# A change to a kernel

A Trainium2 kernel in raw Bass. Each change is traced through the code before it is run; then its result is given, and at the end why.

## The inputs

From the reference program:

~~~python
kernel_name = 'mk_hybrid_d2_jaxref_r4_56f1ab'
~~~

The reference program's inputs, by name, type and shape:

~~~text
L0_attn_a_x: float32 [1, 4096, 256]
L0_attn_a_W_qkv: float32 [768, 256]
L0_attn_a_W_o: float32 [256, 256]
L0_attn_b_W_Q: float32 [256, 256]
L0_attn_b_W_K: float32 [256, 256]
L0_attn_b_W_V: float32 [256, 256]
L0_attn_b_W_O: float32 [256, 256]
L0_ffn_W_exp: float32 [256, 1024]
L0_ffn_b_exp: float32 [1024]
L0_ffn_up_weights: float32 [10, 512, 2, 2]
L0_ffn_up_bias: float32 [1024]
L0_ffn_down_weights: float32 [10, 512, 2, 2]
L0_ffn_W_con: float32 [1024, 256]
L0_ffn_b_con: float32 [256]
L0_ffn_down_bias: float32 [256]
L1_attn_a_Wq: float32 [256, 1024]
L1_attn_a_Wk: float32 [256, 1024]
L1_attn_a_Wv: float32 [256, 1024]
L1_attn_a_Wo: float32 [1024, 256]
L1_attn_a_bo: float32 [256]
L1_attn_b_Wq: float32 [256, 256]
L1_attn_b_bq: float32 [256]
L1_attn_b_Wdown: float32 [256, 64]
L1_attn_b_bdown: float32 [64]
L1_attn_b_Wup: float32 [64, 512]
L1_attn_b_bup: float32 [512]
L1_attn_b_Wout: float32 [256, 256]
L1_attn_b_bout: float32 [256]
L1_ffn_w_gate: int32 [768, 256]
L1_ffn_w_up: int32 [768, 256]
L1_ffn_w_down: int32 [256, 768]
~~~

## The kernel

This version passes the check below. Parts that the changes do not touch are left out, as marked.

~~~python
from contextlib import ExitStack
import concourse.bass as bass
from concourse import mybir
F32 = mybir.dt.float32
BF16 = mybir.dt.bfloat16
I32 = mybir.dt.int32
ACT = mybir.ActivationFunctionType
ALU = mybir.AluOpType
AX = mybir.AxisListType
P = 128
BANK = 512
S = 4096
D = 256
DK = D // P
H = 16
HD = D // H
TILES = S // P
CHUNK = 512
# ... lines 19 to 26 left out
class Head:
    def __init__(self, turn, r):
        self.turn, self.r = turn, r
    def at(self, per_head, c):
        return self.turn * (3 * per_head) + (self.r * per_head + c)
# ... lines 32 to 41 left out
    def slot(self):
        return self.r % 3
def each_head(eng, body, turns, rest):
    with eng.Fori(0, turns) as turn:
# ... lines 46 to 49 left out
def begin_at_one(sp, *semaphores):
    for s in semaphores:
        sp.sem_inc(s, 1)
# ... lines 53 to 65 left out
def attention(nc, sem, tag, q_parts, k_parts, v_cols_dram, heads_out, consts, beside=None):
# ... lines 67 to 73 left out
    FS, NS, NE = 3, 3, 8
    COPIES = (max(i for i, tiles in enumerate(rounds) if any(t[1] < 4 for t in tiles)), R - 1)
    LOADED = 7 * DMA
    with ExitStack() as ctx:
        def sb(name, shape, dt):
            return ctx.enter_context(nc.sbuf_tensor(f"{tag}_{name}", shape, dt))
        def ps(name, shape):
            return ctx.enter_context(nc.psum_tensor(f"{tag}_{name}", shape, F32))
# ... lines 82 to 107 left out
        def _(sp):
            def load(h):
                q, k, n, full = q_rows[:, h.slot, :], k_rows[:, h.slot, :], h.index, loaded[h.slot]
# ... lines 111 to 116 left out
                sp.dma_start(v_cols[:, h.slot], v_cols_dram[n]).then_inc(full, DMA)
            def store_shift(h):
                sp.wait_ge(first_read, h.past(J, J))
                for row, part in ((ROWS, shift_hi), (ROWS + 1, shift_lo)):
                    sp.dma_start(q_rows[row:row + 1, h.slot, :].rearrange("o (t q) -> o t q", t=TILES),
# ... lines 122 to 136 left out
            sp.sem_inc(acc_read, 2)
# ... lines 138 to 144 left out
            for r in range(4):
                step(Head(4, r), 12 + r + 2 < H, 12 + r + 1 == H)
            for s in range(2):
                sp.wait_ge(out_stored[s], 1 + H * 4 * DMA)
        @block.gpsimd
        def _(pool):
            for slot in range(3):
                pool.memset(k_rows[ROWS:ROWS + 2, slot, :], 1.0).then_inc(constants_set, 1)
# ... lines 153 to 158 left out
        def _(pe):
            def first_job(h, j):
                qt, k0, width, diagonal, _ = jobs[j]
                pe.wait_ge(first_read, h.past(J, max(0, j - FS + 1)))
                done = pe.matmul(first_ps[:, j % FS, 0:width], q_rows[0:ROWS, h.slot, qt * P:(qt + 1) * P],
                                 k_rows[0:ROWS, h.slot, k0:k0 + width], start=True, stop=diagonal is None)
# ... lines 165 to 171 left out
            def scores(h, t):
                kt, c, start, masked = rounds[t // 4][t % 4]
                slot, q0 = t % NS, c * BANK
                pe.wait_ge(exp_ready, h.at(T, t + 1))
                done = pe.matmul(second_ps[:, slot, start:BANK], k_rows[0:ROWS + 2, h.slot, kt * P:(kt + 1) * P],
                                 q_rows[0:ROWS + 2, h.slot, q0 + start:q0 + BANK], start=True, stop=not masked)
                if masked:
                    done = pe.matmul(second_ps[:, slot, start:start + P], ident_bf[:, :], mask_second[:, :],
                                     start=False, stop=True)
                done.then_inc(second_ready, 1)
            def times_v(h, g):
                for p, (kt, c, start, _) in enumerate(rounds[g]):
# ... lines 184 to 186 left out
                    pe.matmul(acc_ps[32 * p:32 * p + VW, c // 4, start:BANK], v_cols[:, h.slot, kt, :],
# ... lines 188 to 197 left out
            def step(h, last):
                n, j = h.next(1), len(jobs) + 1 if last else 0
                if not last:
                    pe.wait_ge(loaded[n.slot], n.filled(LOADED))
# ... lines 202 to 226 left out
        def _(act):
            def exponentials(h, g):
# ... lines 229 to 233 left out
            def step(h, last):
                for g in range(R):
                    if g + 1 < R:
                        exponentials(h, g + 1)
                    elif not last:
                        exponentials(h.next(1), 0)
                    if g in COPIES:
                        copy_out(h, g)
            def copy_out(h, g):
# ... lines 243 to 245 left out
                nc.scalar.copy(out_t[:, s, :], acc_ps[:, s, :]).then_inc(acc_read, 1)
            act.sem_inc(exp_ready, NS)
            act.sem_inc(pv_done, NE)
            exponentials(Head(0, 0), 0)
# ... lines 250 to 284 left out
        self.turn, self.r = turn, parity
    def at(self, per_chunk, c):
        return self.turn * (2 * per_chunk) + (self.r * per_chunk + c)
# ... lines 288 to 297 left out
def each_chunk(eng, ahead, work, before=None):
# ... lines 299 to 305 left out
    with eng.Fori(0, CHUNKS // 2 - 1) as turn:
# ... lines 307 to 310 left out
def two_ahead(eng, load, work):
    load(Chunk(0, 0))
    load(Chunk(0, 1))
    with eng.Fori(0, CHUNKS // 2 - 1) as turn:
# ... lines 315 to 320 left out
class Stage:
    def __init__(self, nc, sem, ctx, tag):
        self.nc, self.ctx, self.tag, self.new_sem = nc, ctx, tag, sem
    def sb(self, name, shape, dt=F32):
        return self.ctx.enter_context(self.nc.sbuf_tensor(f"{self.tag}_{name}", shape, dt))
    def ps(self, name, shape):
        return self.ctx.enter_context(self.nc.psum_tensor(f"{self.tag}_{name}", shape, F32))
# ... lines 328 to 331 left out
class Normed:
    def __init__(self, st, x, ident):
        self.st, self.nc, self.x, self.ident = st, st.nc, by_chunk(x), ident
# ... lines 335 to 362 left out
    def normalise(self, dve, n):
        self.measure(dve, n)
        self.apply(dve, n)
    def measure(self, dve, n):
# ... lines 367 to 371 left out
        dve.sem_inc(self.passed, 1)
# ... lines 373 to 377 left out
    def apply(self, dve, n):
# ... lines 379 to 381 left out
        for t in range(TPC):
            self.nc.vector.tensor_scalar(self.normed[:, t, :], raw[:, t, :], self.moments[:, t, 0:1],
                                         self.inverse[:, t:t + 1], ALU.subtract, ALU.mult).then_inc(self.normed_ready, 1)
    def turn(self, pe, n):
        pe.wait_ge(self.normed_ready, n.past(TPC, TPC))
        pe.wait_ge(self.xt_ready, n.past(DK, 0))
        for k in range(DK):
            for t in range(TPC):
                done = pe.transpose(self.turned_ps[:, k, t * P:(t + 1) * P], self.normed[:, t, k * P:(k + 1) * P],
                                    self.ident[:, :])
            done.then_inc(self.turned_ready, 1)
    def copy(self, act, n):
        for k in range(DK):
            act.wait_ge(self.turned_ready, n.past(DK, k + 1))
            self.nc.scalar.copy(self.xt[:, n.parity, k, :], self.turned_ps[:, k, :]).then_inc(self.xt_ready, 1)
def turn_weights(nc, sem, tag, ident, matrices):
    pieces = []
    for src, dst, factor in matrices:
        rows, cols = src.shape
# ... lines 401 to 404 left out
    with ExitStack() as ctx:
        st = Stage(nc, sem, ctx, tag)
# ... lines 407 to 423 left out
        def _(dve):
            for i, (_, _, factor) in enumerate(pieces):
                if factor is not None:
# ... lines 427 to 429 left out
                    nc.vector.tensor_scalar(raw[i % N][:, :], raw_int[i % N][:, :], factor, None,
                                            ALU.mult).then_inc(dequantised, 1)
# ... lines 432 to 445 left out
        def _(act):
            for i, (_, dst, _) in enumerate(pieces):
# ... lines 448 to 450 left out
                nc.scalar.copy(turned[:, i % N].rearrange("p k r -> p (k r)"),
# ... lines 452 to 456 left out
def swapped_columns(nc, eng, dst, src, done):
    a, b = (t.rearrange("p (g two) -> p g two", two=2) for t in (src, dst))
    for half in range(2):
        eng.tensor_copy(b[:, :, half], a[:, :, 1 - half]).then_inc(done, 1)
def project(nc, sem, tag, x, ident, q_parts, k_parts, v_cols_dram, weights, rotary=None):
    with ExitStack() as ctx:
        st = Stage(nc, sem, ctx, tag)
        front = Normed(st, x, ident)
# ... lines 465 to 475 left out
        v_tiles = st.sb("v_tiles", [P, H, TPC, VW])
        pair_ps = st.ps("pair_ps", [P, 2, 2, BANK])
        v_ps = st.ps("v_ps", [P, 2, BANK])
# ... lines 479 to 493 left out
        def _(sp):
# ... lines 495 to 506 left out
            def work(n, ahead_next):
# ... lines 508 to 511 left out
                for u, (kind, m) in enumerate(UNITS):
                    b = u % 2
                    sp.wait_ge(cut_done[b], n.past(2, u // 2 + 1))
                    sp.sem_inc(passed[2], 1)
# ... lines 516 to 526 left out
        def cut(eng, n, u):
            b = u % 2
            step = cut_step[b]
            if partner_w:
                eng.wait_ge(pair_read, n.at(4, u + 3))
                eng.tensor_tensor(value[:, b], rot_a[:, b], rot_b[:, b], ALU.add).then_inc(step, 1)
                eng.wait_ge(step, n.at(2 * CUT, CUT * (u // 2) + 1))
            else:
                eng.wait_ge(pair_read, n.at(4, u + 3))
            eng.wait_ge(parts_stored[b], n.past(2 * DMA, u // 2 * DMA))
            base = 1 if partner_w else 0
            eng.sem_inc(passed[b], 1)
            eng.tensor_copy(parts[:, b, 0], value[:, b]).then_inc(step, 1)
            eng.wait_ge(step, n.at(2 * CUT, CUT * (u // 2) + base + 1))
            eng.tensor_tensor(rest[:, b], value[:, b], parts[:, b, 0], ALU.subtract).then_inc(step, 1)
            eng.wait_ge(step, n.at(2 * CUT, CUT * (u // 2) + base + 2))
            eng.sem_inc(passed[b], 1)
            eng.tensor_copy(parts[:, b, 1], rest[:, b]).then_inc(step, 1 if partner_w else 2)
            eng.wait_ge(step, n.at(2 * CUT, CUT * (u // 2) + CUT))
            eng.tensor_tensor(parts[:, b, 2], rest[:, b], parts[:, b, 1], ALU.subtract).then_inc(cut_done[b], 1)
# ... lines 547 to 559 left out
        def _(pe):
# ... lines 561 to 563 left out
            def work(n, ahead_next):
                xt = front.xt[:, n.parity]
                pe.wait_ge(front.xt_ready, n.past(DK, DK))
                for i in range(2):
                    pe.wait_ge(v_read, n.at(2, i + 1))
                    for j in range(2):
                        t = 2 * i + j
                        for k in range(DK):
                            done = pe.matmul(v_ps[:, i, j * D:(j + 1) * D], xt[:, k, t * P:(t + 1) * P], wv[:, k, :],
# ... lines 573 to 589 left out
        def _(act):
            act.wait_ge(v_tiles_set, 2)
            act.sem_inc(pair_read, 2)
            act.sem_inc(v_read, 2)
            def work(n, ahead_next):
                act.wait_ge(v_stored, n.past(DMA, 0))
                for i in range(2):
                    act.wait_ge(v_ready, n.at(2, i + 1))
                    nc.scalar.copy(v_tiles[:, :, 2 * i:2 * i + 2, 0:HD].rearrange("p h t c -> p t h c"),
                                   v_ps[:, i, :].rearrange("p (t h c) -> p t h c", t=2, h=H)).then_inc(v_read, 1)
                if not partner_w:
                    for u in range(4):
# ... lines 602 to 606 left out
                        nc.scalar.copy(value[:, b], pair_ps[:, b, 0, :]).then_inc(pair_read, 1)
                else:
                    ahead_next()
            each_chunk(act, lambda n: front.copy(act, n), work)
        @block.vector
        def _(dve):
# ... lines 613 to 617 left out
            def work(n, ahead_next):
                for u, (kind, m) in enumerate(UNITS):
                    b = u % 2
                    if partner_w:
# ... lines 622 to 625 left out
                        for i, rot in enumerate((rot_a, rot_b)):
                            table = cos_sin[:, n.parity, i, :]
                            done = nc.vector.tensor_tensor(rot[:, b], pair_ps[:, b, i, :], table, ALU.mult)
# ... lines 629 to 635 left out
def merge_heads(nc, sem, tag, x, x_out, heads_out, w_out):
    with ExitStack() as ctx:
        st = Stage(nc, sem, ctx, tag)
        w = st.sb("w", [P, DK, D])
        spread = st.sb("spread", [H, DK, P])
        raw = st.sb("raw", [P, 2, TPC, D])
        rows = st.sb("rows", [P, 2, DK, CHUNK])
        sums = st.sb("sums", [H, 2, CHUNK])
        over = st.sb("over", [H, CHUNK])
# ... lines 645 to 656 left out
        def _(sp):
            begin_at_one(sp, scaled_ready, spread_ready, y_added, *y_stored)
            sp.dma_start(w[:, :, :], w_out.rearrange("(k p) n -> p k n", p=P)).then_inc(w_loaded, DMA)
            def load(n):
# ... lines 661 to 663 left out
                for m in range(DK):
                    sp.dma_start(rows[:, n.parity, m, :], cut[m * H // 2:(m + 1) * H // 2, 0:HD, :]).then_inc(full, DMA)
# ... lines 666 to 708 left out
        def _(dve):
            def ahead(n):
# ... lines 711 to 713 left out
                for m in range(DK):
                    dve.wait_ge(spread_ready, n.past(DK, m + 1))
                    nc.vector.tensor_tensor(scaled[:, n.parity, m, :], over_ps[:, m, :], rows[:, n.parity, m, :],
                                            ALU.mult).then_inc(scaled_ready, 1)
# ... lines 718 to 726 left out
def feed_forward(nc, sem, tag, x, x_out, ident, hidden, w_in, w_gate, w_down, in_bias=None, out_biases=()):
    M = hidden // P
    gated = w_gate is not None
    with ExitStack() as ctx:
        st = Stage(nc, sem, ctx, tag)
        front = Normed(st, x, ident)
# ... lines 733 to 814 left out
        def _(act):
            act.wait_ge(w_loaded, W_LOADS)
            act.sem_inc(act_ready, 2)
# ... lines 818 to 827 left out
            each_chunk(act, lambda n: front.copy(act, n), work)
        @block.vector
        def _(dve):
            def work(n, ahead_next):
                for m in range(M if gated else 0):
# ... lines 833 to 835 left out
                    nc.vector.tensor_tensor(act_t[:, m, :], up_ps[:, m % 2, 1, :], silu_t[:, m % 2, :],
                                            ALU.mult).then_inc(act_ready, 1)
# ... lines 838 to 847 left out
            each_chunk(dve, lambda n: front.normalise(dve, n), work)
# ... lines 849 to 853 left out
def linear_state(nc, sem, tag, x, ident, w_k, w_v, state_out):
    with ExitStack() as ctx:
        st = Stage(nc, sem, ctx, tag)
        front = Normed(st, x, ident)
# ... lines 858 to 864 left out
        v_ps = st.ps("v_ps", [P, BANK])
# ... lines 866 to 870 left out
        v_copied = st.sem("v_copied")
# ... lines 872 to 899 left out
        def _(pe):
            pe.wait_ge(w_loaded, 2 * DMA)
            def work(n, ahead_next):
                xt = front.xt[:, n.parity]
                pe.wait_ge(front.xt_ready, n.past(DK, DK))
                for t in range(TPC):
# ... lines 906 to 913 left out
                    for f in range(HALVES):
                        pe.wait_ge(v_copied, n.at(TPC * HALVES, HALVES * t + f + 1))
                        for k in range(DK):
                            done = pe.matmul(v_ps[:, :], xt[:, k, t * P:(t + 1) * P], wv[:, k, f * BANK:(f + 1) * BANK],
# ... lines 918 to 922 left out
            def product(n, t):
                pe.wait_ge(phi_ready, n.at(TPC * HALVES, HALVES * t + HALVES + 2))
                pe.wait_ge(v_copied, n.at(TPC * HALVES, HALVES * t + HALVES + 1))
# ... lines 926 to 934 left out
        def _(act):
            act.sem_inc(v_copied, 1)
            act.sem_inc(products, 2)
            act.wait_ge(ones_set, 1)
            def work(n, ahead_next):
                for t in range(TPC):
# ... lines 941 to 944 left out
                    for f in range(HALVES):
                        act.wait_ge(v_ready, n.at(TPC * HALVES, HALVES * t + f + 1))
                        nc.scalar.copy(v_ones[:, t % 2, f * HL // 2:(f + 1) * HL // 2, 0:EL],
                                       v_ps[:, :].rearrange("p (h c) -> p h c", c=EL)).then_inc(v_copied, 1)
                ahead_next()
            each_chunk(act, lambda n: front.copy(act, n), work)
        @block.vector
        def _(dve):
            dve.sem_inc(phi_ready, 2)
# ... lines 954 to 974 left out
            each_chunk(dve, lambda n: front.normalise(dve, n), work)
            dve.wait_ge(state_added, 1 + CHUNKS * 3)
            dve.wait_ge(wide_set, 1)
            for h in range(2):
                rows, c0 = slice(h * EL, (h + 1) * EL), h * (EL + 1)
                nc.vector.tensor_copy(wide[rows, 0, :, h * EL:(h + 1) * EL], state[rows, :, c0:c0 + EL]).then_inc(wide_set, 1)
                nc.vector.tensor_copy(wide[rows, 1, :, h * EL:(h + 1) * EL],
                                      state[rows, :, c0 + EL:c0 + EL + 1].broadcast_to([EL, PAIRS, EL])).then_inc(wide_set, 1)
def linear_output(nc, sem, tag, x, x_out, ident, w_q, state_in, w_out, bias):
    with ExitStack() as ctx:
        st = Stage(nc, sem, ctx, tag)
        front = Normed(st, x, ident)
# ... lines 987 to 1071 left out
        def _(act):
# ... lines 1073 to 1086 left out
            each_chunk(act, lambda n: front.copy(act, n), work)
        @block.vector
        def _(dve):
            dve.sem_inc(phi_ready, 2)
            def work(n, ahead_next):
                def low_of(a):
                    dve.wait_ge(q_ready, n.at(PAIRS, a + 1))
                    nc.vector.tensor_scalar(low[:, a % 2, :], q_ps[:, a % 2, :], 0.0, None, ALU.min).then_inc(low_ready, 1)
                def phi_of(a):
                    dve.wait_ge(exp_ready, n.at(PAIRS, a + 1))
                    dve.wait_ge(top_ready, n.past(PAIRS, max(0, a - 1)))
                    nc.vector.scalar_tensor_tensor(phi[:, a % 2, :], q_ps[:, a % 2, :], 0.0, low[:, a % 2, :],
                                                   ALU.max, ALU.add).then_inc(phi_ready, 1)
                def divide(a):
                    dve.wait_ge(z_copied, n.past(PAIRS, a + 1))
                    nc.vector.reciprocal(z[:, a % 2, :], z[:, a % 2, :]).then_inc(over_ready, 1)
                    dve.wait_ge(over_ready, n.at(PAIRS, a + 1))
                    dve.wait_ge(top_ready, n.past(PAIRS, a + 1))
                    nc.vector.tensor_tensor(outs[:, a, :], top_ps[:, :], z[:, a % 2, :], ALU.mult).then_inc(out_ready, 1)
                low_of(0)
                phi_of(0)
                for a in range(PAIRS):
                    if a + 1 < PAIRS:
                        low_of(a + 1)
                        phi_of(a + 1)
                    if a == PAIRS - 2:
                        ahead_next()
                    divide(a)
                dve.wait_ge(biased, n.at(2, 2))
                dve.wait_ge(y_stored[n.parity], 1 + n.turn * DMA + n.r // 2 * DMA)
                for i in range(2):
                    dve.wait_ge(y_ready, n.at(2, i + 1))
                    nc.vector.tensor_tensor(y[:, n.parity, 2 * i:2 * i + 2, :].rearrange("p t d -> p (t d)"), y_ps[:, i, :],
                                            front.raw[:, n.parity, 2 * i:2 * i + 2, :].rearrange("p t d -> p (t d)"),
                                            ALU.add).then_inc(y_added, 1)
            each_chunk(dve, lambda n: front.normalise(dve, n), work)
LATENT = 64
SHARE = 8
TURN = 2 * TPC
class Tile:
    def __init__(self, turn, r):
        self.turn, self.r = turn, r
    def at(self, c):
        return self.turn * TURN + (self.r + c)
    def steps(self, per_tile, c):
        return self.turn * (TURN * per_tile) + (self.r * per_tile + c)
    @property
    def slot(self):
        return self.r % 2
    @property
    def chunk(self):
        return Chunk(self.turn, self.r // TPC)
def each_tile(eng, steps, ahead):
    def body(turn, r, present=lambda r: True):
        for lag, step in steps:
            if present(r - lag):
                step(Tile(turn, r - lag))
    ahead(Chunk(0, 0))
    for r in range(TPC):
        if r == TPC - 1:
            ahead(Chunk(0, 1))
        body(0, r, lambda r: r >= 0)
    with eng.Fori(0, CHUNKS // 2 - 1) as turn:
        for r in range(TPC, TPC + TURN):
            if r % TPC == TPC - 1:
                ahead(Chunk(turn, r // TPC + 1))
            body(turn, r)
    for r in range(TPC, TURN + max(lag for lag, _ in steps)):
        body(CHUNKS // 2 - 1, r, lambda r: r < TURN)
def attention_over_heads(nc, sem, tag, x, x_out, ident, weights, rotary):
    Wq, bq, Wdown, bdown, Wup, bup, Wout, bout = weights
    with ExitStack() as ctx:
        st = Stage(nc, sem, ctx, tag)
        front = Normed(st, x, ident)
        wq, w_down = st.sb("wq", [P, DK, D]), st.sb("w_down", [P, DK, LATENT])
        w_up = st.sb("w_up", [LATENT + 1, 2, D])
        w_out = st.sb("w_out", [P, DK, D])
        b_rows, ones = st.sb("b_rows", [1, 2, D]), st.sb("ones", [1, P])
        b_down = st.sb("b_down", [LATENT, 1])
        cos_sin = st.sb("cos_sin", [P, 2, TILES, HD])
        latent = st.sb("latent", [LATENT + 1, 2, CHUNK])
        rot_a, rot_b = st.sb("rot_a", [P, 2 * D]), st.sb("rot_b", [P, 2 * D])
        qk = st.sb("qk", [P, 2, 2 * D])
        v_t = st.sb("v_t", [P, 2, H, HD])
        score_terms = st.sb("score_terms", [P, 2, H, H, HD])
        scores = st.sb("scores", [P, 2, H, H])
        exps = st.sb("exps", [P, 2, H, H])
        probs = st.sb("probs", [P, 2, H, H])
        out_terms = st.sb("out_terms", [P, 2, H, H, HD])
        row_max, row_sum = st.sb("row_max", [P, H]), st.sb("row_sum", [P, H])
        over = st.sb("over", [P, H])
        attended_t = st.sb("attended_t", [P, 2, DK, P])
        y = st.sb("y", [P, 2, TPC, D])
        qk_ps = st.ps("qk_ps", [P, 2, BANK])
        v_ps, latent_ps = st.ps("v_ps", [P, D]), st.ps("latent_ps", [LATENT, CHUNK])
        back_ps, y_ps = st.ps("back_ps", [P, DK, P]), st.ps("y_ps", [P, D])
        w_loaded, ones_set = st.sem("w_loaded"), st.sem("ones_set")
        latent_ready, latent_read = st.sem("latent_ready"), st.sem("latent_read")
        qk_ready, v_ready, v_copied = st.sem("qk_ready"), st.sem("v_ready"), st.sem("v_copied")
        products_made = st.sem("products_made")
        qk_rotated = st.sem("qk_rotated")
        terms_made, scores_made = st.sem("terms_made"), st.sem("scores_made")
        max_made, shifted, exp_made = st.sem("max_made"), st.sem("shifted"), st.sem("exp_made")
        sum_made, over_made = st.sem("sum_made"), st.sem("over_made")
        probs_made = st.sem("probs_made")
        out_terms_made = [st.sem("out_terms_made0"), st.sem("out_terms_made1")]
        back_ready, back_copied = st.sem("back_ready"), st.sem("back_copied")
        y_ready, y_added = st.sem("y_ready"), st.sem("y_added")
        x_in_y = [st.sem("x_in_y0"), st.sem("x_in_y1")]
        y_stored = [st.sem("y_stored0"), st.sem("y_stored1")]
        loads = [(wq[:, :, :], Wq.rearrange("(k p) n -> p k n", p=P)), (w_out[:, :, :], Wout.rearrange("(k p) n -> p k n", p=P)),
                 (w_down[:, :, :], Wdown.rearrange("(k p) n -> p k n", p=P)),
                 (b_down[:, :], bdown.rearrange("(p o) -> p o", o=1)),
                 (b_rows[:, 0, :], bq.rearrange("(o n) -> o n", o=1)), (b_rows[:, 1, :], bout.rearrange("(o n) -> o n", o=1)),
                 (cos_sin[:, 0], rotary[0]), (cos_sin[:, 1], rotary[1])]
        for i in range(2):
            loads.append((w_up[0:LATENT, i, :].rearrange("p (h c) -> p h c", c=HD),
                          Wup.rearrange("p (h two c) -> two p h c", two=2, c=HD)[i]))
            loads.append((w_up[LATENT:LATENT + 1, i, :].rearrange("p (h c) -> p h c", c=HD),
                          bup.rearrange("(o h two c) -> two o h c", o=1, two=2, c=HD)[i]))
        W_LOADS = len(loads) * DMA
        block = ctx.enter_context(nc.Block())
        @block.sync
        def _(sp):
            begin_at_one(sp, latent_read, *front.from_one)
            for dst, src in loads:
                sp.dma_start(dst, src).then_inc(w_loaded, DMA)
            def load(n, normed=True, residual=True):
                if normed:
                    front.load(sp, n)
                if residual:
                    sp.dma_start(y[:, n.parity], by_chunk(x)[n.index]).then_inc(x_in_y[n.parity], DMA)
            def work(n, load_later):
                sp.wait_ge(front.normed_ready, n.past(TPC, TPC))
                load_later(residual=False)
                sp.wait_ge(y_added, n.at(TPC, TPC + 2))
                sp.dma_start(by_chunk(x_out)[n.index], y[:, n.parity]).then_inc(y_stored[n.parity], DMA)
                sp.wait_ge(y_stored[n.parity], n.turn * DMA + (n.r // 2 + 1) * DMA)
                load_later(normed=False)
            two_ahead(sp, load, work)
            for b in range(2):
                sp.wait_ge(y_stored[b], CHUNKS // 2 * DMA)
        def multiply(eng, i, half):
            heads = (slice(0, SHARE), slice(SHARE, H))[half]
            shape = [P, heads.stop - heads.start, H, HD]
            eng.wait_ge(v_copied, i.at(3))
            eng.wait_ge(back_ready, i.at(1))
            p = probs[:, i.slot, :, heads].rearrange("p h (g o) -> p g h o", o=1).broadcast_to(shape)
            v = v_t[:, i.slot, heads, :].rearrange("p g (o d) -> p g o d", o=1).broadcast_to(shape)
            eng.tensor_tensor(out_terms[:, i.slot, heads], p, v, ALU.mult).then_inc(out_terms_made[half], 1)
        @block.gpsimd
        def _(pool):
            front.start_power(pool)
            pool.memset(ones[:, :], 1.0).then_inc(ones_set, 1)
            pool.wait_ge(ones_set, 1)
            pool.memset(latent[LATENT:LATENT + 1, :, :], 1.0).then_inc(ones_set, 1)
            pool.wait_ge(ones_set, 2)
            pool.sem_inc(terms_made, 2)
            pool.sem_inc(out_terms_made[1], 2)
            def multiply_qk(i):
                pool.wait_ge(qk_rotated, i.at(3))
                pool.wait_ge(scores_made, i.at(1))
                q = qk[:, i.slot, 0:D].rearrange("p (h o d) -> p h o d", o=1, d=HD).broadcast_to([P, H, H, HD])
                k = qk[:, i.slot, D:2 * D].rearrange("p (o g d) -> p o g d", o=1, d=HD).broadcast_to([P, H, H, HD])
                pool.tensor_tensor(score_terms[:, i.slot], q, k, ALU.mult).then_inc(terms_made, 1)
                pool.wait_ge(terms_made, i.at(3))
            def multiply_v(i):
                pool.wait_ge(probs_made, i.at(3))
                multiply(pool, i, 1)
                pool.wait_ge(out_terms_made[1], i.at(3))
            each_tile(pool, [(0, multiply_qk), (2, multiply_v)], lambda n: front.power(pool, n))
        @block.tensor
        def _(pe):
            pe.wait_ge(w_loaded, W_LOADS)
            pe.wait_ge(ones_set, 2)
            pe.sem_inc(back_ready, 2)
            def make_latent(n):
                pe.wait_ge(front.xt_ready, n.past(DK, DK))
                pe.wait_ge(latent_read, n.past(1, 0))
                for k in range(DK):
                    done = pe.matmul(latent_ps[:, :], w_down[:, k, :], front.xt[:, n.parity, k, :],
                                     start=k == 0, stop=k == DK - 1)
                done.then_inc(latent_ready, 1)
            def project_tile(i):
                n, tokens = i.chunk, slice(i.r % TPC * P, (i.r % TPC + 1) * P)
                if i.r % TPC == 0:
                    make_latent(n)
                pe.wait_ge(qk_rotated, i.at(1))
                for k in range(DK):
                    pe.matmul(qk_ps[:, i.slot, 0:D], front.xt[:, n.parity, k, tokens], wq[:, k, :], start=k == 0, stop=False)
                pe.matmul(qk_ps[:, i.slot, 0:D], ones[:, :], b_rows[:, 0, :], start=False, stop=True)
                pe.wait_ge(latent_read, n.past(1, 1))
                pe.matmul(qk_ps[:, i.slot, D:2 * D], latent[:, n.parity, tokens], w_up[:, 0, :],
                          start=True, stop=True).then_inc(qk_ready, 1)
                pe.wait_ge(v_copied, i.at(2))
                pe.matmul(v_ps[:, :], latent[:, n.parity, tokens], w_up[:, 1, :],
                          start=True, stop=True).then_inc(v_ready, 1)
            def turn_back(i):
                pe.wait_ge(out_terms_made[0], i.at(1))
                pe.wait_ge(out_terms_made[1], i.at(3))
                pe.wait_ge(back_copied, i.at(2))
                for k in range(DK):
                    for g in range(H):
                        done = pe.matmul(back_ps[:, k, :], out_terms[:, i.slot, g, k * H // 2:(k + 1) * H // 2, :]
                                         .rearrange("p h d -> p (h d)"), ident[:, :], start=g == 0, stop=g == H - 1)
                done.then_inc(back_ready, 1)
            def project_out(i):
                pe.wait_ge(back_copied, i.at(3))
                pe.wait_ge(y_added, i.at(2))
# ... lines 1296 to 1302 stand in the diff
            act.sem_inc(v_copied, 2)
            act.sem_inc(back_copied, 2)
            def copy_latent(n):
                act.wait_ge(latent_ready, n.at(1, 1))
                nc.scalar.activation(latent[0:LATENT, n.parity, :], latent_ps[:, :], ACT.Identity,
                                     bias=b_down[:, 0:1]).then_inc(latent_read, 1)
            def copy_v(i):
                if i.r % TPC == 0:
                    copy_latent(i.chunk)
                act.wait_ge(v_ready, i.at(1))
                act.wait_ge(back_ready, i.at(1))
                nc.scalar.copy(v_t[:, i.slot, :, :].rearrange("p g d -> p (g d)"), v_ps[:, :]).then_inc(v_copied, 1)
            def exponentials(i):
                act.wait_ge(shifted, i.at(1))
                act.wait_ge(probs_made, i.at(1))
                nc.scalar.activation(exps[:, i.slot, :, :], scores[:, i.slot, :, :], ACT.Exp,
                                     scale=HD ** -0.5).then_inc(exp_made, 1)
# ... lines 1320 to 1326 stand in the diff
            dve.sem_inc(qk_rotated, 2)
            dve.sem_inc(scores_made, 2)
            dve.sem_inc(probs_made, 2)
            dve.sem_inc(y_added, 2)
            def rotate(i):
                def halves(t):
                    return t.rearrange("p (h two j) -> p h two j", two=2, j=HD // 2)
                dve.wait_ge(qk_ready, i.at(1))
                dve.wait_ge(qk_rotated, i.at(2))
                both = qk_ps[:, i.slot, :]
                tile = bass.ds(i.turn * TURN + i.r, 1)
                nc.vector.tensor_tensor(rot_a[:, :].rearrange("p (h d) -> p h d", d=HD),
                                        both.rearrange("p (h d) -> p h d", d=HD),
                                        cos_sin[:, 0, tile, :].broadcast_to([P, 2 * H, HD]),
                                        ALU.mult).then_inc(products_made, 1)
                for half in range(2):
                    nc.vector.tensor_tensor(halves(rot_b[:, :])[:, :, half, :], halves(both)[:, :, 1 - half, :],
                                            cos_sin[:, 1, tile, half * HD // 2:(half + 1) * HD // 2]
                                            .broadcast_to([P, 2 * H, HD // 2]),
                                            ALU.mult).then_inc(products_made, 1)
                dve.wait_ge(products_made, i.steps(3, 3))
                dve.wait_ge(terms_made, i.at(1))
                nc.vector.tensor_tensor(qk[:, i.slot, :], rot_a[:, :], rot_b[:, :], ALU.add).then_inc(qk_rotated, 1)
            def shift_scores(i):
                dve.wait_ge(terms_made, i.at(3))
                nc.vector.tensor_reduce(scores[:, i.slot, :, :], score_terms[:, i.slot], AX.X, ALU.add).then_inc(scores_made, 1)
                dve.wait_ge(scores_made, i.at(3))
                nc.vector.tensor_reduce(row_max[:, :], scores[:, i.slot, :, :], AX.X, ALU.max).then_inc(max_made, 1)
                dve.wait_ge(max_made, i.at(1))
                nc.vector.tensor_tensor(scores[:, i.slot, :, :], scores[:, i.slot, :, :],
                                        row_max[:, :].rearrange("p (h o) -> p h o", o=1).broadcast_to([P, H, H]),
                                        ALU.subtract).then_inc(shifted, 1)
            def attend(i):
                dve.wait_ge(exp_made, i.at(1))
                nc.vector.tensor_reduce(row_sum[:, :], exps[:, i.slot, :, :], AX.X, ALU.add).then_inc(sum_made, 1)
                dve.wait_ge(sum_made, i.at(1))
                nc.vector.reciprocal(over[:, :], row_sum[:, :]).then_inc(over_made, 1)
                dve.wait_ge(over_made, i.at(1))
                dve.wait_ge(back_ready, i.at(1))
                nc.vector.tensor_tensor(probs[:, i.slot, :, :], exps[:, i.slot, :, :],
                                        over[:, :].rearrange("p (h o) -> p h o", o=1).broadcast_to([P, H, H]),
                                        ALU.mult).then_inc(probs_made, 1)
                dve.wait_ge(probs_made, i.at(3))
                multiply(dve, i, 0)
            def add_y(i):
                n, t = i.chunk, i.r % TPC
                dve.wait_ge(y_ready, i.at(1))
                if t == 0:
# ... lines 1375 to 1381 stand in the diff
    W = 2 * PAIRS_BF
    st = Stage(nc, sem, ctx, "fold")
    rows = [st.sb("rows0", [P, DK, W]), st.sb("rows1", [P, DK, W])]
    line = [st.sb("line0", [1, W]), st.sb("line1", [1, W])]
    product, line_product = st.sb("product", [P, DK, PAIRS_BF]), st.sb("line_product", [1, PAIRS_BF])
    pair_w = [st.sb("pair_w0", [P, PAIRS_BF, 2, 2]), st.sb("pair_w1", [P, PAIRS_BF, 2, 2])]
    last_bias = st.sb("last_bias", [1, W])
    rows_loaded, line_loaded, *pair_loaded, stored = dma_sems
    step = st.sem("step")
    def program(pool):
        done = [0]
        def chained(ins):
            done[0] += 1
            ins.then_inc(step, 1)
            pool.wait_ge(step, done[0])
        def load_pairs(n):
            weights = up_weights[n] if n < BF_STAGES else down_weights[2 * BF_STAGES - 1 - n]
            pool.dma_start(pair_w[n % 2][:, :, :, :].rearrange("p k i j -> p (k i j)"),
                           weights.rearrange("k i j -> (k i j)").partition_broadcast(P)).then_inc(pair_loaded[n % 2], DMA)
        def stage(src, dst, tmp, weights, stride, transposed, count):
            halves = [t.rearrange("p (n two s) -> p n two s", two=2, s=stride) for t in (src, dst)]
            t = tmp.rearrange("p (n s) -> p n s", s=stride)
            w = weights.rearrange("p (n s) i j -> p n s i j", s=stride)
            for i in range(2):
                for j in range(2):
                    wij = w[:, :, :, j, i] if transposed else w[:, :, :, i, j]
                    out = t if j else halves[1][:, :, i, :]
                    chained(pool.tensor_tensor(out, halves[0][:, :, j, :], wij, ALU.mult))
                chained(pool.tensor_tensor(halves[1][:, :, i, :], halves[1][:, :, i, :], t, ALU.add))
        pool.dma_start(rows[0][:, :, :], w_exp.rearrange("(k p) n -> p k n", p=P)).then_inc(rows_loaded, DMA)
        pool.dma_start(line[0][:, :], b_exp.rearrange("(o n) -> o n", o=1)).then_inc(line_loaded, DMA)
        pool.dma_start(last_bias[:, :], up_bias.rearrange("(o n) -> o n", o=1)).then_inc(line_loaded, DMA)
        load_pairs(0)
        load_pairs(1)
        pool.wait_ge(rows_loaded, DMA)
        pool.wait_ge(line_loaded, 2 * DMA)
        for n in range(2 * BF_STAGES):
            down = n >= BF_STAGES
            stride = 1 << (2 * BF_STAGES - 1 - n if down else n)
            if n == BF_STAGES:
                chained(pool.tensor_tensor(line[0][:, :], line[0][:, :], last_bias[:, :], ALU.add))
                pool.dma_start(w_up_out.rearrange("(k p) n -> p k n", p=P), rows[0][:, :, :]).then_inc(stored, DMA)
                pool.dma_start(bias_out.rearrange("(o n) -> o n", o=1), line[0][:, :]).then_inc(stored, DMA)
                pool.wait_ge(stored, 2 * DMA)
                pool.dma_start(rows[0][:, :, :], w_con_turned.rearrange("(k p) n -> p k n", p=P)).then_inc(rows_loaded, DMA)
                pool.wait_ge(rows_loaded, 2 * DMA)
            pool.wait_ge(pair_loaded[n % 2], (n // 2 + 1) * DMA)
            w = pair_w[n % 2][:, :, :, :]
            for k in range(DK):
                stage(rows[n % 2][:, k, :], rows[1 - n % 2][:, k, :], product[:, k, :], w, stride, down, n)
            if not down:
                stage(line[n % 2][:, :], line[1 - n % 2][:, :], line_product[:, :], w[0:1], stride, False, n)
            if n + 2 < 2 * BF_STAGES:
                load_pairs(n + 2)
        pool.dma_start(w_down_out.rearrange("(k p) n -> p k n", p=P), rows[0][:, :, :]).then_inc(stored, DMA)
        pool.wait_ge(stored, 3 * DMA)
    return program
HID0, HID1 = 1024, 768
def run_stage(nc, stage, *args, **kwargs):
    with ExitStack() as ctx:
        used = []
        def sem(name):
            used.append(ctx.enter_context(nc.semaphore(name)))
            return used[-1]
        stage(nc, sem, *args, **kwargs)
        with nc.Block() as block:
            @block.gpsimd
            def _(pool):
                for s in used:
                    pool.sem_clear(s)
def first_attention(nc, sem, ins, by_head, v_cols, heads_out, consts, w_con_t, folded):
    with ExitStack() as ctx:
        beside = fold_butterflies(nc, sem, ctx, ins["L0_ffn_W_exp"], ins["L0_ffn_b_exp"],
                                  ins["L0_ffn_up_weights"], ins["L0_ffn_up_bias"], w_con_t,
                                  ins["L0_ffn_down_weights"], *folded)
        attention(nc, sem, "a0", *by_head, v_cols, heads_out, consts, beside)
def program(nc, ins, out):
    with ExitStack() as ctx:
        def dram(name, shape, dt=F32):
            return nc.dram_tensor(name, shape, dt, kind="Internal").ap()
# ... lines 1462 to 1473 left out
        v_cols = dram("v_cols", [H, P, TILES, VW])
        heads_out = dram("heads_out", [H, HD + 1, S])
# ... lines 1476 to 1532 left out
def kernel(**inputs):
# ... lines 1534 to 1538 left out
    def give(name, a):
        arrays[f"in_{name}_dram"] = a
        ins[name] = nc.dram_tensor(f"in_{name}_dram", a.shape, mybir.dt.from_np(a.dtype), kind="ExternalInput").ap()
# ... lines 1542 to 1549 left out
~~~

## The check

Each version is built for the chip and then run in the instruction-level simulator with its race detector on. The run must end, and the outputs must be finite and agree with the reference within bounds. A version can fail by a data race, a semaphore race, a deadlock, NaN or inf, wrong values, a read of memory that it has not written, or a refusal by the build. The simulator fills memory that was never written with NaN and refuses most reads of bytes that still belong to an earlier tile.

## Change 1, to the kernel above

~~~diff
--- before.py
+++ after.py
@@ -1296,7 +1296,7 @@
                 for k in range(DK):
                     pe.matmul(y_ps[:, :], attended_t[:, i.slot, k, :], w_out[:, k, :], start=k == 0, stop=False)
                 pe.matmul(y_ps[:, :], ones[:, :], b_rows[:, 1, :], start=False, stop=True).then_inc(y_ready, 1)
-            each_tile(pe, [(0, project_tile), (3, project_out), (2, turn_back)], lambda n: front.turn(pe, n))
+            each_tile(pe, [(0, project_tile), (4, project_out), (3, turn_back)], lambda n: front.turn(pe, n))
         @block.scalar
         def _(act):
             act.wait_ge(w_loaded, W_LOADS)
@@ -1320,7 +1320,7 @@
             def copy_back(i):
                 act.wait_ge(back_ready, i.at(3))
                 nc.scalar.copy(attended_t[:, i.slot, :, :], back_ps[:, :, :]).then_inc(back_copied, 1)
-            each_tile(act, [(0, copy_v), (1, exponentials), (2, copy_back)], lambda n: front.copy(act, n))
+            each_tile(act, [(0, copy_v), (1, exponentials), (3, copy_back)], lambda n: front.copy(act, n))
         @block.vector
         def _(dve):
             dve.wait_ge(w_loaded, W_LOADS)
@@ -1375,7 +1375,7 @@
                     dve.wait_ge(x_in_y[n.parity], n.turn * DMA + (n.r // 2 + 1) * DMA)
                 nc.vector.tensor_tensor(y[:, n.parity, t, :], y_ps[:, :], y[:, n.parity, t, :],
                                         ALU.add).then_inc(y_added, 1)
-            each_tile(dve, [(0, rotate), (3, add_y), (2, attend), (1, shift_scores)], lambda n: front.normalise(dve, n))
+            each_tile(dve, [(0, rotate), (5, add_y), (1, shift_scores), (2, attend)], lambda n: front.normalise(dve, n))
 BF_STAGES, PAIRS_BF = 10, 512
 def fold_butterflies(nc, sem, ctx, w_exp, b_exp, up_weights, up_bias, w_con_turned, down_weights,
                      dma_sems, w_up_out, bias_out, w_down_out):
~~~

### Trace

1. The diff, hunk by hunk.
   - PE's `each_tile`: `project_out` goes from lag 3 to 4 and `turn_back` from lag 2 to 3. These touch `y_ps`, `back_ps`, `attended_t`, `out_terms`, and semaphores `back_ready`, `back_copied`, `y_ready`.
   - ACT's: `copy_back` goes from lag 2 to 3, touching `attended_t`, `back_copied`.
   - DVE's: `add_y` goes from lag 3 to 5 and `shift_scores` now precedes `attend`, touching `y`, `y_added`, `scores`, `row_max`, `probs`.
   - The pool list `[(0, multiply_qk), (2, multiply_v)]` is unchanged.

2. Counts. `TPC` is 512 / 128 = 4 and `TURN` is 8. `i.at(c)` is `turn * 8 + r + c`, so tile number plus c. The prologue of `each_tile` runs r = 0..3 with `present` r - lag >= 0. `ahead(Chunk(0, 1))` runs before the body of r = 3.

3. PE order after the change.
   - r = 0, 1, 2: only `project_tile(0)`, `(1)`, `(2)`.
   - r = 3: `front.turn` for chunk 1, `project_tile(3)`, then `turn_back(0)`.
   - r = 4: `project_tile(4)`, `project_out(0)`, `turn_back(1)`.

4. Who raises `back_ready`? `pe.sem_inc(back_ready, 2)` gives 2, and `done.then_inc(back_ready, 1)` in `turn_back(i)` brings i + 3. A wait for `i.at(1)` therefore means `turn_back(i - 2)` is complete. The waiters are `copy_v`, `attend`, and `multiply` on both DVE and pool. These are slot guards for the two slots of `v_t`, `probs` and `out_terms`, and they were not moved.

5. Can ACT's `copy_v` still proceed?
   - `copy_v(0)` needs `back_ready` >= 1: met by 2.
   - `copy_v(1)` needs 2: met.
   - `copy_v(2)` needs 3: this requires `turn_back(0)`, which stands on PE at r = 3 behind `project_tile(3)`.

6. What does `project_tile(3)` need? It contains `pe.wait_ge(v_copied, i.at(2))`, which is 5. `act.sem_inc(v_copied, 2)` gives 2; `copy_v(0)` makes 3, `copy_v(1)` makes 4, and `copy_v(2)` makes 5. So PE reaches `turn_back(0)` only after `copy_v(2)`, while `copy_v(2)` waits for `turn_back(0)`. Each engine's program stands at a wait whose only increment is behind the other's wait.

7. Could another increment break this cycle? `v_copied` is raised only by ACT's initial 2 and by `copy_v`. `back_ready` is raised only by PE's initial 2 and `turn_back`. The printed code of this stage holds no third source. Each wait runs in its engine's program order, so ACT cannot pass `copy_v(2)` to reach anything later either.

8. Did the old lags avoid it? With `turn_back` at lag 2, `turn_back(0)` sat at r = 2 behind `project_tile(2)`, whose wait is `v_copied` >= 4, met by `copy_v(1)`. That one needs only `back_ready` >= 2. The old order has one tile of slack, and the new lag consumes it.

9. Does an earlier stop hide this one? PE's `front.turn` at r = 3 needs DVE's normalisation of chunk 1. DVE's r = 2 body is `rotate(2)`, `shift_scores(1)`, `attend(0)`. `attend(0)` needs `exp_made` >= 1, from `exponentials(0)` in ACT's r = 1 body, ahead of `copy_v(2)`. `back_ready` >= 1 is met. Pool's `multiply_v(0)` then has `probs_made` at 3. Nothing printed blocks PE before `project_tile(3)`, and a block there would be a hang as well.

10. The reorder on DVE. Does `shift_scores(r - 1)` before `attend(r - 2)` race on anything? `row_max` belongs to the former and `row_sum`, `over` to the latter; `scores` and `exps` are guarded by their own waits. At r = 2, `shift_scores(1)` needs `terms_made` 4, from `multiply_qk(1)` in pool's r = 1 body. It closes.

11. `add_y` at lag 5: `project_out(i)` waits `y_added` >= i + 2, which is `add_y(i - 1)`. For i = 1, PE at r = 5 needs `add_y(0)` from DVE r = 5, after `rotate(5)`. `rotate(5)` needs `qk_ready` 6, issued by `project_tile(5)` earlier on PE. No cycle closes through that pair.

12. Could data be damaged first? Before the stop, tiles 0 to 3 only use guarded slots, and no guard was removed. Operands and sizes are unchanged, so the build has no new shape to refuse.

13. Forecast: the cycle of steps 5 and 6 holds on every schedule, in the prologue, with ACT at `back_ready` >= 3 holding 2 and PE at `v_copied` >= 5 holding 4. The run is expected to hang in this stage.

Verdict before the run: it deadlocks (chance of passing: 2 in 100).

### Result

The version deadlocked.

~~~text
DeadlockException: Deadlock detected!
simulate(): machine quiescent with 12 timeline(s) still parked — deadlock:
  Core 0: ACT waits for PE, PE waits for ACT.
  The program has branches, so an instruction said to be still to come may never run.
  Core 0: ACT is stuck at I-31523 (TensorCopy, kernel.py:1314): a3_back_ready (Sem209) is 2 and must be >= 3. PE I-30718 (Matmult, kernel.py:1290) would add 1, but comes 33 instructions after I-30683, where PE is stuck; 15 more instructions would add to it.
  Core 0: PE is stuck at I-30683 (Matmult, kernel.py:1282): a3_v_copied (Sem222) is 4 and must be >= 5. ACT I-31523 (TensorCopy, kernel.py:1314) would add 1, but ACT is stuck at it; 13 more instructions would add to it.
  Core 0: PL is stuck at I-30459 (EventSemaphore, just before kernel.py:1236): a3_probs_made (Sem212) is 3 and must be >= 4. DVE I-31813 (TensorTensor, kernel.py:1366) would add 1, but comes 3 instructions after I-31808, where DVE is stuck; 14 more instructions would add to it.
  Core 0: SP is stuck at I-33598 (FusedRegOps, just before kernel.py:1223): a3_y_added (Sem206) is 2 and must be >= 6. DVE I-31862 (TensorTensor, kernel.py:1376) woul
~~~

## Trying a fix

Steps 5 and 6 found it: `a3_back_ready` 2 of 3 is ACT's `copy_v(2)`; `a3_v_copied` 4 of 5 is PE's `project_tile(3)`. `v_t` needs only both `multiply(i - 2)` reads. Also mended: step 11 missed lag 5 giving `Tile(0, -1)` at r = 4.

~~~diff
--- before.py
+++ after.py
@@ -1283,5 +1283,5 @@
                           start=True, stop=True).then_inc(v_ready, 1)
             def turn_back(i):
-                pe.wait_ge(out_terms_made[0], i.at(1))
+                pe.wait_ge(out_terms_made[0], i.at(3))
                 pe.wait_ge(out_terms_made[1], i.at(3))
                 pe.wait_ge(back_copied, i.at(2))
@@ -1311,5 +1311,6 @@
                     copy_latent(i.chunk)
                 act.wait_ge(v_ready, i.at(1))
-                act.wait_ge(back_ready, i.at(1))
+                act.wait_ge(out_terms_made[0], i.at(1))
+                act.wait_ge(out_terms_made[1], i.at(1))
                 nc.scalar.copy(v_t[:, i.slot, :, :].rearrange("p g d -> p (g d)"), v_ps[:, :]).then_inc(v_copied, 1)
             def exponentials(i):
@@ -1328,4 +1329,5 @@
             dve.sem_inc(scores_made, 2)
             dve.sem_inc(probs_made, 2)
+            dve.sem_inc(out_terms_made[0], 2)
             dve.sem_inc(y_added, 2)
             def rotate(i):
@@ -1376,5 +1378,5 @@
                 nc.vector.tensor_tensor(y[:, n.parity, t, :], y_ps[:, :], y[:, n.parity, t, :],
                                         ALU.add).then_inc(y_added, 1)
-            each_tile(dve, [(0, rotate), (5, add_y), (1, shift_scores), (2, attend)], lambda n: front.normalise(dve, n))
+            each_tile(dve, [(0, rotate), (4, add_y), (1, shift_scores), (2, attend)], lambda n: front.normalise(dve, n))
 BF_STAGES, PAIRS_BF = 10, 512
 def fold_butterflies(nc, sem, ctx, w_exp, b_exp, up_weights, up_bias, w_con_turned, down_weights,
~~~

`copy_v(2)` now waits for both halves of `multiply(0)`, issued in the r = 2 bodies of DVE and pool, so neither stands behind `project_tile(3)`. Both semaphores start at 2, hence `turn_back` asks for i + 3. Lag 4 begins the loop at tile 0 and matches `project_out`. The risk is a semaphore race on the new waits; in-order increments make that unlikely. Chance of passing: 88 in 100.

The patched version passed the check.

The run confirms that waiting for both `multiply(i - 2)` halves ends the deadlock, so the patch cures it; nothing was run on a chip. The lag-4 hunk for `add_y` was not run alone: that lag 5 hands `add_y` a `Tile(0, -1)` follows from the loop bounds of `each_tile`, and that this does harm follows from `add_y`, whose wait on `y_ready` would then be for 0 and whose increment would put `y_added` one tile ahead. That lag 4 begins the loop at tile 0 rests on `TPC` being 4. `TPC` is defined in left-out lines, but the message bears the value out: SP waits for `a3_y_added` >= 6, which is `TPC + 2` for the first chunk. It gives up one of the two bodies by which the change delayed `add_y`; the other lags and the `shift_scores` order stay.

## Why change 1 failed

The deciding rule comes from the code: each engine issues in order, and neither wait has another source. Before the change, `turn_back(i)` at lag 2 stood one body ahead of `project_tile(i + 3)`, which needs its increment through `copy_v(i + 2)`. A chip would hang as well (not run); the Trainium skill's "Debugging Trainium Hangs" lists unsatisfiable semaphore waits as a cause.

The trace in hindsight. Steps 5 and 6 decided it, and the values forecast in step 13 are those printed. Step 10 is wrong in one reason, though not in its conclusion: `shift_scores` has no wait of its own on ACT's read of `scores`. Its slot is safe because `attend(i - 2)`, earlier in DVE's order, waits for `exp_made` from `exponentials(i - 2)`. Step 11 checked `add_y` at lag 5 for a cycle only, and not the first tile that the loop hands it: the prologue of `each_tile` filters negative tiles, but the loop starts at r = 4 without that filter. The deadlock came before that point.

The result settles step 9's doubt: PE does reach `project_tile(3)`. Pool's `probs_made` stands at 3, so `attend(0)` had run, and DVE is likely parked in `attend(1)`, behind `exponentials(1)`. The patched version keeps `shift_scores` before `attend` and passed, so that reorder was not the fault. Apart from the left-out call of this stage in `program` and the left-out definition of `TPC`, the verdict did not depend on left-out lines.

To carry over. When a pipeline step that frees a slot is moved to a later lag, recount its semaphore's seed and the slot count. Then check whether any step now ahead of it on its own engine waits, directly or through other engines, for a step that its increment would release. Check also that no lag exceeds the number of bodies in the prologue, unless the loop filters out negative tiles too.
